# A change to a kernel

A Trainium2 kernel in raw Bass. Each change is traced through the code before it is run; then its result is given, and at the end why.

## The inputs

From the reference program:

~~~python
kernel_name = 'mk_vit_tower_d1_tok_img768_r4_48a25b'
~~~

The reference program's inputs, by name, type and shape:

~~~text
x: float32 [64, 3, 96, 96]
L0_tok_conv_w: float32 [192, 3, 16, 16]
L0_tok_conv_b: float32 [192]
L0_tok_pos_table: float32 [1024, 192]
L0_attn_Wq: float32 [192, 192]
L0_attn_Wk: float32 [192, 192]
L0_attn_bk: float32 [192]
L0_attn_Wv: float32 [192, 192]
L0_attn_bv: float32 [192]
L0_attn_gq: float32 [192]
L0_attn_gk: float32 [192]
L0_attn_Wo: float32 [192, 192]
L0_attn_bo: float32 [192]
L0_ffn_Ws: float32 [192, 9]
L0_ffn_bs: float32 [9]
L0_ffn_W1: float32 [9, 192, 768]
L0_ffn_b1: float32 [9, 768]
L0_ffn_W2: float32 [9, 768, 192]
L0_ffn_b2: float32 [9, 192]
~~~

## The kernel

This version passes the check below. Parts that the changes do not touch are left out, as marked.

~~~python
from contextlib import ExitStack
import concourse.bass as bass
from concourse import mybir
F32 = mybir.dt.float32
I32 = mybir.dt.int32
ALU = mybir.AluOpType
ACT = mybir.ActivationFunctionType
AX = mybir.AxisListType
P = 128
IMAGES, CHANNELS, SIDE = 64, 3, 96
PATCH = 16
GRID = SIDE // PATCH
SEQ = GRID * GRID
TOKENS = IMAGES * SEQ
TILES = TOKENS // P
D = 192
DB = D - P
PIXELS = CHANNELS * PATCH * PATCH
KC = PIXELS // P
HEADS, HD = 12, 16
HEADS_A = P // HD
TRIPLE = 3
# ... lines 23 to 29 stand in the diff
WCOLS = DFF + FH
EXPERTS = 9
EPS = 1e-5
HALF = P // 2
HALVES = (TOKENS + (EXPERTS - 1) * (HALF - 1)) // HALF
GROUPS = (HALVES + 1) // 2
SPLIT = (EXPERTS - 1) // 2
WHOLE = GROUPS - SPLIT
ROW = D + 2
ROW_PARTS = ((0, 2), (2, 8), (8, TILES))
BASES_FIRST = 12
FOUR = 4
FOURS = IMAGES // FOUR
FT = FOUR * SEQ
KEYS = SEQ // 2
KW = TRIPLE * KEYS
MB = 2 * FOUR
NP = 2 * MB
NS = NP * SEQ
NK = 2 * FOUR * P
XT_AT, PROJECT_AT, QKT_AT = 1, 2, 3
SPREAD_AT, SCORE_AT, WEIGH_AT = 5, 6, 7
WO_AT, XN2_AT, ROUTE_AT = 8, 9, 10
UP_AT, DOWN_AT = 17, 18
# ... lines 54 to 60 stand in the diff
ZERO_AT = 9
RING = 4
ROWS_RING = 8
TE = TILES * EXPERTS
POS_TABLE_SIDE = 32
CONSTS = {}
_at = 0
for _name, _n in (("ident", P), ("before", P), ("ones", P), ("first", EXPERTS), ("thresholds", TILES),
                  ("groups", GROUPS), ("keep", TE), ("heads_a", HEADS_A), ("heads_b", HEADS - HEADS_A),
                  ("parity", 2)):
    CONSTS[_name] = (_at, _at + _n)
    _at += _n
NCONST = _at
def at_step(s, first, count):
    return s - first if 0 <= s - first < count else None
def done_by(s, first, count):
    return max(0, min(s - first + 1, count))
# ... lines 78 to 81 left out
def placed(table, s, place):
    found = [t for t, at in table.items() if at == (s, place)]
    return found[0] if found else None
def placed_before(table, s, place=0):
    return len([t for t, at in table.items() if at < (s, place)])
TURNED = {}
for _s in range(STEPS):
    for _kind, _t in (("x", at_step(_s, XT_AT, TILES)), ("qk", at_step(_s, QKT_AT, TILES)),
                      ("y", placed(XN2_PLACE, _s, 0)), ("y", placed(XN2_PLACE, _s, 1))):
        if _t is not None:
            TURNED[_kind, _t] = len(TURNED) + 1
def vit_kernel(nc, patches, conv_w, conv_b, pos, w_qkv, w_o, gq, gk, w_router, w1, w1_rest, w2, b2, consts, ids, out):
# ... lines 94 to 96 left out
    with ExitStack() as ctx:
        def sb(name, cols, dt=F32):
            return ctx.enter_context(nc.sbuf_tensor(name, [P, cols], dt))
        def sem(name):
            return ctx.enter_context(nc.semaphore(name))
        def psum(name, banks=1):
            return ctx.enter_context(nc.psum_tensor(name, [P, banks * 512], F32))
        conv_bank, turn_bank, qk_bank, vo_bank = (psum(n) for n in ("conv_bank", "turn_bank", "qk_bank", "vo_bank"))
        score_banks = psum("score_banks", 2)
        up_banks = psum("up_banks", 2)
        def half(banks, g):
            return banks[:, g * 512:(g + 1) * 512]
        W1 = sb("W1", WCOLS)
        B1T = sb("B1T", EXPERTS * FC)
        B1R = [sb(f"B1R{i}", FC) for i in range(RING)]
        B1 = sb("B1", P)
        W2 = sb("W2", EXPERTS * FC * D)
        B2 = sb("B2", EXPERTS * D)
        H = sb("H", TILES * D)
# ... lines 116 to 122 stand in the diff
        KEEP1 = sb("KEEP1", TILES)
        SHARE = sb("SHARE", TILES)
        SLOT = sb("SLOT", TILES, I32)
        IDS = sb("IDS", TILES, I32)
        SLOT_ROWS = sb("SLOT_ROWS", 2 * GROUPS)
        GROUP_EXPERT = sb("GROUP_EXPERT", WHOLE + 2 * SPLIT, I32)
        THRESHOLDS = sb("THRESHOLDS", TILES)
        XN2 = sb("XN2", TILES * ROW)
        XN2T = sb("XN2T", TILES * 2 * P)
        HT = [sb(f"HT{i}", DFF) for i in range(2)]
        RT = sb("RT", 7 * TE)
        ZERO = sb("ZERO", ROW)
        def const(name, rows=P):
            a, b = CONSTS[name]
            return CST[0:rows, a:b]
# ... lines 138 to 145 left out
        PT = [cut(KC * P) for _ in range(2)]
        CW = cut(KC * D)
        WQKV = [cut(3 * D) for _ in range(2)]
        XN = [cut(D) for _ in range(2)]
        QKN = [cut(4 * P) for _ in range(2)]
# ... lines 151 to 153 left out
        VS = [cut(FOUR * TRIPLES * DB) for _ in range(2)]
        KR = [cut(NK) for _ in range(2)]
# ... lines 156 to 162 left out
        HTR = HT + [cut(DFF) for _ in range(2)]
        HB = [cut(DFF) for _ in range(2)]
# ... lines 165 to 171 left out
        GAIN = sb("GAIN", 4)
        HM = sb("HM", TRIPLE)
        PM = sb("PM", TRIPLE)
        PM2 = sb("PM2", TRIPLE)
        GM = sb("GM", 2 * TRIPLE)
        STH = sb("STH", 6)
        STH2 = sb("STH2", 6)
        STQK = sb("STQK", 12)
        MVH = [sb(f"MVH{i}", 2) for i in range(2)]
        MVH2 = [sb(f"MVH2{i}", 2) for i in range(2)]
        MVQK = [sb(f"MVQK{i}", 4) for i in range(2)]
# ... lines 183 to 193 left out
        LOG_COL = MB * SEQ
        def xn2_row(t):
            return XN2[:, t * ROW:(t + 1) * ROW]
        def xn2_turned(t):
            return XN2T[:, t * 2 * P:(t + 1) * 2 * P]
        def logits_of(t):
            s = ROUTE_PLACE[t][0]
            return half(score_banks, s % 2 if s >= LATE_AT else 0)[:, LOG_COL:LOG_COL + EXPERTS]
        def common_bank(t):
            return half(score_banks, t % 2) if t + DOWN_AT >= LATE_AT else half(up_banks, 0)
        def qk_of(t):
            return half(up_banks, 1) if t % 2 and t + PROJECT_AT < UP_AT else qk_bank
        def up_weights(n, h):
            return WUP[2 * (n - WHOLE) + h]
        def half_expert(n, h):
            at = WHOLE + 2 * (n - WHOLE) + h
            return GROUP_EXPERT[0:1, at:at + 1]
# ... lines 211 to 217 left out
        mixer_w_in = sem("mixer_w_in")
# ... lines 219 to 234 left out
        taken = sem("taken")
# ... lines 236 to 250 left out
        s_shifted = sem("s_shifted")
# ... lines 252 to 264 left out
        ffn_t_done = sem("ffn_t_done")
        ffn_xt = sem("ffn_xt")
        f1_done = sem("f1_done")
        gelu_done = sem("gelu_done")
        b1_in = sem("b1_in")
        b1_turned = sem("b1_turned")
        b1_ready = sem("b1_ready")
        w1_in = [sem(f"w1_in{i}") for i in range(RING)]
        b1_copied = sem("b1_copied")
        up_w_in = [sem(f"up_w_in{i}") for i in range(SPLIT)]
        down_w_copied = sem("down_w_copied")
        split_up_done = sem("split_up_done")
        split_biased = sem("split_biased")
# ... lines 278 to 283 stand in the diff
        log_exp = sem("log_exp")
        chosen = sem("chosen")
        ranks_done = sem("ranks_done")
        slots_ready = sem("slots_ready")
        groups_ready = sem("groups_ready")
        zeroed = sem("zeroed")
        packed_zeroed = sem("packed_zeroed")
        scattered = sem("scattered")
        xr_in = [sem(f"xr_in{i}") for i in range(ROWS_RING)]
        rows_tagged = sem("rows_tagged")
        slot_rows_in = sem("slot_rows_in")
        y_scaled = sem("y_scaled")
        y_added = [sem(f"y_added{i}") for i in range(RING)]
# ... lines 297 to 302 left out
        def _(sp):
            def load_rows(part):
                t0, t1 = ROW_PARTS[part]
                sp.dma_start(H[:, t0 * D:t1 * D], pos[:, t0 * D:t1 * D]).then_inc(pos_in[part], 16)
# ... lines 307 to 312 left out
            for rows, n in ((slice(0, P), P), (slice(P, D + 1), DB + 1)):
                w = WQKV[rows.start // P][0:n]
                sp.dma_start(w[:, 0:D], w_qkv[rows, 0:D]).then_inc(qkv_w_in, 16)
                sp.dma_start(w[:, D:D + P], w_qkv[rows, D + DB:2 * D]).then_inc(qkv_w_in, 16)
                sp.dma_start(w[:, D + P:2 * D], w_qkv[rows, D:D + DB]).then_inc(qkv_w_in, 16)
                sp.dma_start(w[:, 2 * D:3 * D], w_qkv[rows, 2 * D:3 * D]).then_inc(qkv_w_in, 16)
# ... lines 319 to 325 left out
            def load_v2(q):
# ... lines 327 to 333 left out
                for part in range(2):
                    for copy in range(TRIPLE):
                        row = part * DB + copy * KEYS
                        sp.dma_start(V2[q % 2][row:row + KEYS, :].rearrange("p (n d) -> p n d", n=FOUR),
                                     v_by_image[part * KEYS:(part + 1) * KEYS, q * FOUR:(q + 1) * FOUR, :]).then_inc(v2_in[q % 2], 16)
            def load_up(dst, e, landed):
                sp.dma_start(dst[:, 0:DFF], w1[:, bass.ds(e * DFF, DFF)]).then_inc(landed, 16)
                for g in range(2):
                    sp.dma_start(dst[g * DB:g * DB + DB, DFF:WCOLS],
                                 w1_rest[0:DB, bass.ds(e * DFF + g * FH, FH)]).then_inc(landed, 16)
            def load_down(e, landed):
                cols = slice(e * FC * D, (e + 1) * FC * D)
                sp.dma_start(W2[:, cols], w2[:, cols]).then_inc(landed, 16)
            def load_gains():
                sp.wait_ge(cleared, CLEARED)
                for j, g in enumerate((gq, gk)):
                    for t in range(TRIPLES):
                        b, c = t % 2, t // 2
                        sp.dma_start(GAIN[b * DB:b * DB + TW, 2 * j + c:2 * j + c + 1], g[t * TW:(t + 1) * TW]).then_inc(gains_in, 16)
            def load_mixer():
                for t in range(TRIPLES):
                    b, c = t % 2, t // 2
# ... lines 356 to 362 stand in the diff
            for s in range(STEPS):
                if s == 3:
                    load_rows(2)
                    load_gains()
                if s == 6:
                    load_mixer()
                if 2 <= s < TILES:
                    load_patch(s)
                kv, k2, ke = at_step(s, PROJECT_AT + 2, TILES), at_step(s, SPREAD_AT + 2, FOURS), at_step(s, 9, EXPERTS)
                if kv is not None:
                    store_v(kv)
                if k2 is not None:
                    load_v2(k2)
# ... lines 376 to 378 left out
                elif ke is not None:
# ... lines 380 to 394 left out
            def load_half_up(n, h):
                if n == WHOLE and h == 0:
                    sp.wait_ge(groups_ready, 2)
                    sp.wait_ge(kr_ready, FOURS)
                elif n == WHOLE + 2 and h == 0:
# ... lines 400 to 439 left out
        def _(pe):
            ident = const("ident")
            def conv(t):
# ... lines 443 to 449 left out
                for c in range(KC):
                    last = pe.matmul(conv_bank[:, 0:D], PT[t % 2][:, c * P:c * P + P], CW[:, c * D:c * D + D],
                                     start=c == 0, stop=c == KC - 1)
                last.then_inc(conv_done, 1)
            def transpose_tile(src, dst):
                pe.transpose(dst[:, 0:P], src[:, 0:P], ident)
                return pe.transpose(dst[0:DB, P:2 * P], src[:, P:D], ident)
            def turn_bank_free(kind, t):
                if TURNED[kind, t] > 1:
                    pe.wait_ge(taken, TURNED[kind, t] - 1)
# ... lines 460 to 465 left out
            def transpose_qk(t):
                pe.wait_ge(qk_normed, t + 1)
                turn_bank_free("qk", t)
                for j in range(4):
                    last = pe.transpose(turn_bank[:, j * P:j * P + P], QKN[t % 2][:, j * P:j * P + P], ident)
                last.then_inc(turned, 1)
# ... lines 472 to 475 left out
            def project(t):
                s = t + PROJECT_AT
                pe.wait_ge(taken, TURNED["x", t])
# ... lines 479 to 483 left out
                x, qk = XT[t % 2], qk_of(t)
                pe.matmul(qk[:, 0:2 * D], x[:, 0:P], WQKV[0][:, 0:2 * D], start=True, stop=False)
                pe.matmul(qk[:, 0:2 * D], x[0:DB + 1, P:2 * P], WQKV[1][0:DB + 1, 0:2 * D], start=False, stop=True).then_inc(qk_done, 1)
                if t >= 1:
                    pe.wait_ge(v_copied, t)
                if done_by(s - 1, WEIGH_AT, FOURS):
                    pe.wait_ge(o_copied, done_by(s - 1, WEIGH_AT, FOURS))
                pe.matmul(vo_bank[:, 0:D], x[:, 0:P], WQKV[0][:, 2 * D:3 * D], start=True, stop=False)
                pe.matmul(vo_bank[:, 0:D], x[0:DB + 1, P:2 * P], WQKV[1][0:DB + 1, 2 * D:3 * D], start=False, stop=True).then_inc(v_done, 1)
            def scores(q):
                pe.wait_ge(kr_ready, q + 1)
                if q >= 1:
# ... lines 496 to 501 stand in the diff
                        to = (n * 2 + c) * SEQ
                        m = c * FOUR + n
                        for b in range(2):
                            rows = slice(b * DB, b * DB + TW)
                            image = c * TOKENS + q * FT + n * SEQ
                            for part in range(2):
                                at = m * P + part * DB
                                last = pe.matmul(half(score_banks, b)[part * DB:part * DB + keys, to:to + SEQ],
                                                 KR[q % 2][rows, at:at + keys], QK[rows, image:image + SEQ], start=True, stop=True)
                last.then_inc(scores_done, 1)
            def weigh_v(q):
                s = q + WEIGH_AT
                pe.wait_ge(vs_ready, q + 1)
                pe.wait_ge(v_copied, done_by(s, PROJECT_AT, TILES))
                if q >= 1:
                    pe.wait_ge(o_copied, q)
                width = DB if q == 0 else TW
                for c in range(2):
                    for n in range(FOUR):
                        for b in range(2):
                            at = (n * TRIPLES + 2 * c + b) * DB
                            m = b * MB + n * 2 + c
                            col = O_COL + c * FT + n * SEQ
                            last = pe.matmul(vo_bank[b * DB:b * DB + width, col:col + SEQ], VS[q % 2][:, at:at + width],
                                             PR[q % 2][:, m * SEQ:(m + 1) * SEQ], start=True, stop=True)
                last.then_inc(pv_done, 1)
            def project_o(t):
                pe.wait_ge(o_copied, fours_for(t))
                if t == 0:
                    pe.wait_ge(mixer_w_in, 16 * 9)
                pe.wait_ge(h_added, done_by(WO_PLACE[t][0], 0, TILES))
                if t >= 1:
                    pe.wait_ge(h2_added, t)
                a, b = (QK[:, c * TOKENS + t * P:c * TOKENS + (t + 1) * P] for c in range(2))
                pe.matmul(conv_bank[:, 0:D], a[0:OROWS], WO[0:OROWS, 0:D], start=True, stop=False)
                pe.matmul(conv_bank[:, 0:D], b[0:OROWS + 1], WO[0:OROWS + 1, D:2 * D], start=False, stop=True).then_inc(w_done, 1)
            def route(t):
                s = ROUTE_PLACE[t][0]
                pe.wait_ge(taken, TURNED["y", t])
                if t >= 1:
                    pe.wait_ge(log_copied, t)
                if done_by(s - 1, SCORE_AT, FOURS):
                    pe.wait_ge(s_shifted, done_by(s - 1, SCORE_AT, FOURS))
                if s >= LATE_AT:
                    pe.wait_ge(y_used, s - DOWN_AT - 1)
# ... lines 547 to 553 stand in the diff
                    if guard is not None and at == 0:
                        pe.wait_ge(gelu_done, 2 * guard + 1 + g)
                    pe.matmul(half(banks, g)[:, at:at + P], w[:, c * P:c * P + P], x[:, 0:P],
                              start=at == 0, stop=False, skip_group_check=True)
            def up_rest(x, w, banks):
                for c in range(FC // 2):
                    at = c * P
                    for g in range(2):
                        rows = slice(g * DB, g * DB + DB)
                        last = pe.matmul(half(banks, g)[:, at:at + P], w[rows, DFF + at:DFF + at + P], x[rows, P:2 * P],
                                         start=False, stop=True, skip_group_check=True)
                        if c == FC // 2 - 1:
                            last.then_inc(f1_done, 1)
            def down(n, h, expert, to):
                for c in range(FC):
                    if c % (FC // 2) == 0:
                        pe.wait_ge(gelu_done, 2 * n + 1 + c // (FC // 2))
                    last = pe.matmul(to[:, 0:D], h[:, c * P:c * P + P], W2[:, bass.ds((expert * FC + c) * D, D)],
                                     start=c == 0, stop=c == FC - 1)
                last.then_inc(y_done, 1)
            def common_up(t):
# ... lines 575 to 578 left out
                elif t + DOWN_AT <= LATE_AT:
                    pe.wait_ge(y_used, t)
                pe.wait_ge(taken, TURNED["y", t])
                up_wide(t, xn2_turned(t), W1, up_banks, t - 1 if t >= 1 else None)
                up_rest(xn2_turned(t), W1, up_banks)
            def common_down(t):
                if t + DOWN_AT >= LATE_AT:
                    pe.wait_ge(s_shifted, FOURS)
                    pe.wait_ge(log_copied, placed_before(ROUTE_PLACE, t + DOWN_AT, 2))
# ... lines 588 to 597 left out
            def group_banks(n):
                return score_banks if n % 2 else up_banks
            def transpose_group(n):
# ... lines 601 to 603 left out
                elif n == 1:
                    pe.wait_ge(groups_ready, 1)
                transpose_tile(XF[n % ROWS_RING], vo_bank if n % 2 else turn_bank).then_inc(ffn_t_done, 1)
            def mixer(s, place):
                kr, kw, ky = (placed(table, s, place) for table in (ROUTE_PLACE, WO_PLACE, XN2_PLACE))
                if kr is not None:
                    route(kr)
                if kw is not None:
                    project_o(kw)
                if ky is not None:
                    transpose_xn2(ky)
            for s in range(LATE_AT):
                kc, kx, kp, kq = (at_step(s, a, TILES) for a in (0, XT_AT, PROJECT_AT, QKT_AT))
                ks, kv = at_step(s, SCORE_AT, FOURS), at_step(s, WEIGH_AT, FOURS)
                kr, kw, ky = (placed(table, s, 0) for table in (ROUTE_PLACE, WO_PLACE, XN2_PLACE))
                ku, kd = at_step(s, UP_AT, TILES), at_step(s, DOWN_AT, TILES)
                if kc is not None:
# ... lines 621 to 627 stand in the diff
                if kp is not None:
                    project(kp)
                if kq is not None:
                    transpose_qk(kq)
                if kw is not None:
                    project_o(kw)
                if s == B1_AT:
                    pe.wait_ge(b1_in, 16)
                    pe.transpose(half(up_banks, 0)[:, 0:EXPERTS * FC], B1[0:EXPERTS * FC, :],
                                 ident[0:EXPERTS * FC, 0:EXPERTS * FC]).then_inc(b1_turned, 1)
                if ku is not None:
                    common_up(ku)
                if ks is not None:
# ... lines 641 to 668 left out
            def split_narrow(n):
# ... lines 670 to 676 left out
                for h in range(2):
                    for c in range(FC // 2):
                        at = c * P
                        for b in range(2):
                            for g in range(2):
                                rows = slice(g * DB, g * DB + DB)
                                pe.matmul(half(banks, g)[b * HALF:(b + 1) * HALF, at + h * HALF:at + (h + 1) * HALF],
                                          up_weights(n, h)[rows, DFF + at + b * HALF:DFF + at + (b + 1) * HALF],
                                          x[rows, P + h * HALF:P + (h + 1) * HALF],
                                          start=h == 0 and c == 0, stop=False, skip_group_check=True)
            def split_wide(n):
                banks, x = group_banks(n), XTF[n % RING]
                for h in range(2):
                    for c in range(FC):
                        g, at = c // (FC // 2), c % (FC // 2) * P
                        for b in range(2):
                            last = pe.matmul(half(banks, g)[b * HALF:(b + 1) * HALF, at + h * HALF:at + (h + 1) * HALF],
                                             up_weights(n, h)[:, c * P + b * HALF:c * P + (b + 1) * HALF], x[:, h * HALF:(h + 1) * HALF],
                                             start=False, stop=True, skip_group_check=True)
                last.then_inc(split_up_done, 1)
# ... lines 697 to 701 left out
            def split_down(n):
# ... lines 703 to 706 left out
                to = qk_bank if n % 2 else conv_bank
                for c in range(FC):
                    for h in range(2):
                        w = WDOWN[n - WHOLE][:, c * D:(c + 1) * D] if h else W2[:, bass.ds((expert * FC + c) * D, D)]
                        last = pe.matmul(to[h * HALF:(h + 1) * HALF, 0:D], HTR[n % RING][:, c * P + h * HALF:c * P + (h + 1) * HALF],
                                         w, start=c == 0, stop=c == FC - 1)
                last.then_inc(y_done, 1)
# ... lines 714 to 736 left out
        def _(act):
            def copy_xt(t):
                act.wait_ge(turned, TURNED["x", t])
                if t >= 2:
                    act.wait_ge(v_done, t - 1)
                act.activation(XT[t % 2][:, 0:P], turn_bank[:, 0:P], ACT.Copy)
                act.activation(XT[t % 2][0:DB, P:2 * P], turn_bank[0:DB, P:2 * P], ACT.Copy).then_inc(taken, 1)
            def copy_twice(dst, src):
                act.activation(dst[:, 0:P], src[:, 0:P], ACT.Copy)
                act.activation(dst[0:DB, P:2 * P], src[0:DB, P:2 * P], ACT.Copy)
                return act.activation(dst[DB:P, P:2 * P], src[0:DB, P:2 * P], ACT.Copy)
            def copy_xn2(t):
                act.wait_ge(turned, TURNED["y", t])
                copy_twice(xn2_turned(t), turn_bank).then_inc(taken, 1)
            def copy_v(t):
# ... lines 752 to 754 left out
                act.activation(VST[t % 2], vo_bank[:, 0:D], ACT.Copy).then_inc(v_copied, 1)
            def copy_qk(t):
                act.wait_ge(turned, TURNED["qk", t])
                qk = QK[:, :].rearrange("p (j n) -> p j n", j=4)
                act.activation(qk[:, :, t * P:(t + 1) * P], turn_bank[:, 0:4 * P].rearrange("p (j n) -> p j n", j=4),
                               ACT.Copy).then_inc(taken, 1)
            def copy_o(q):
                act.wait_ge(pv_done, q + 1)
                o = QK[0:OROWS, 0:2 * TOKENS].rearrange("p (c n) -> p c n", c=2)
                act.activation(o[:, :, q * FT:(q + 1) * FT],
                               vo_bank[0:OROWS, O_COL:O_COL + 2 * FT].rearrange("p (c n) -> p c n", c=2),
                               ACT.Copy).then_inc(o_copied, 1)
            def exp_scores(q):
                act.wait_ge(s_shifted, q + 1)
                act.activation(PR[q % 2][:, 0:NS], PR[q % 2][:, 0:NS], ACT.Exp, scale=HD ** -0.5).then_inc(exp_done, 1)
            def gelu(n, h, b1, banks, guard):
                for g in range(2):
                    act.wait_ge(f1_done, 2 * n + 1 + g)
                    if guard is not None and g == 0:
                        act.wait_ge(y_done, guard + 1)
                    for c in range(FC // 2):
                        to = g * FH + c * P
                        bias = g * (FC // 2) + c
# ... lines 778 to 783 stand in the diff
                ku = at_step(s, UP_AT, TILES)
                ky, ky1 = (placed(XN2_PLACE, s, place) for place in range(2))
                if s == RANKS_AT:
                    act.wait_ge(log_shifted, 1)
# ... lines 788 to 793 stand in the diff
                    copy_v(kp)
                if kq is not None:
                    copy_qk(kq)
                if s == B1_AT:
                    act.wait_ge(b1_turned, 1)
                    act.activation(B1T[:, :], half(up_banks, 0)[:, 0:EXPERTS * FC], ACT.Copy).then_inc(b1_ready, 1)
                if ku is not None:
                    gelu(ku, HT[ku % 2], B1T, up_banks, ku - 2 if ku >= 2 else None)
                if kv is not None:
                    copy_o(kv)
                if s < LATE_AT and ky is not None:
                    copy_xn2(ky)
                if ky1 is not None:
# ... lines 807 to 818 left out
            for pair in two_by_two(0):
                for n in range(pair[0] + 2, min(pair[0] + 4, GROUPS)):
                    copy_group(n)
                for n in pair:
                    if n >= WHOLE:
                        split_gelu(n)
                    else:
                        act.wait_ge(b1_copied, n + 1)
                        gelu(TILES + n, HTR[n % RING], B1R[n % RING], score_banks if n % 2 else up_banks,
                             TILES + n - RING if n >= RING else (TILES - 1 if n < 2 else None))
        @block.vector
        def _(dve):
            def norm(dst, src, mv, rstd):
                return dve.tensor_scalar(dst, src, mv[:, 0:1], rstd, ALU.subtract, ALU.mult)
            for par in range(2):
                dve.memset(XT[par][DB:DB + 1, P:2 * P], 1.0).then_inc(set_up, 1)
                dve.memset(QKN[par][:, 0:P + OROWS], 0.0).then_inc(cleared, 1)
# ... lines 836 to 842 stand in the diff
            def normalise_x(t):
                dve.wait_ge(h_rstd, t + 1)
                if t >= 2:
                    dve.wait_ge(turned, TURNED["x", t - 2])
                    dve.wait_ge(h_plus_xn, t - 1)
                norm(XN[t % 2], H[:, t * D:(t + 1) * D], MVH[t % 2], RSH[t % 2][:, 0:1]).then_inc(xn_ready, 1)
            def normalise_qk(t):
                dve.wait_ge(qk_rstd, t + 1)
                if t >= 2:
                    dve.wait_ge(turned, TURNED["qk", t - 2])
                bank = qk_of(t)
                for j in range(2):
                    padded = QKN[t % 2][:, 2 * j * P:2 * (j + 1) * P].rearrange("p (t w) -> p t w", t=TRIPLES)[:, :, 0:TW]
                    last = norm(padded, bank[:, j * D:j * D + D].rearrange("p (t w) -> p t w", t=TRIPLES),
                                MVQK[t % 2][:, 2 * j:2 * j + 2], RSQK[t % 2][:, j:j + 1])
                last.then_inc(qk_normed, 1)
            def add_conv(t):
# ... lines 860 to 863 left out
                dve.tensor_tensor(h, conv_bank[:, 0:D], h, ALU.add).then_inc(h_added, 1)
# ... lines 865 to 870 left out
            def stats_qk(t):
                dve.wait_ge(qk_done, t + 1)
                bank = qk_of(t)
                for j in range(2):
                    last = dve.bn_stats(STQK[:, 6 * j:6 * j + 6], bank[:, j * D:j * D + D])
                last.then_inc(qk_stats, 1)
                dve.wait_ge(qk_stats, t + 1)
                ride(dve)
                for j in range(2):
                    last = dve.bn_aggr(MVQK[t % 2][:, 2 * j:2 * j + 2], STQK[:, 6 * j:6 * j + 6])
                last.then_inc(qk_aggr, 1)
            def shift_scores(q):
# ... lines 883 to 885 left out
                scored = score_banks[:, :].rearrange("p (b n) -> p b n", b=2)[:, :, 0:NS // 2]
# ... lines 887 to 890 left out
                dve.tensor_tensor(PR[q % 2][:, :].rearrange("p (b m q) -> p b m q", b=2, q=SEQ), scored,
                                  top.unsqueeze(3).to_broadcast([P, 2, MB, SEQ]), ALU.subtract).then_inc(s_shifted, 1)
            def denominators(q):
# ... lines 894 to 903 left out
                dve.tensor_tensor(R2[q % 2][:, :].rearrange("p (m b h) -> p b m h", b=2, h=TRIPLE),
                                  RC[:, :].rearrange("p (b m) -> p b m", b=2).unsqueeze(3).to_broadcast(shape),
                                  PM[:, :].unsqueeze(1).unsqueeze(1).to_broadcast(shape), ALU.mult).then_inc(denom, 1)
            def make_masks():
# ... lines 908 to 910 left out
                dve.tensor_tensor(HM[:, :], heads[:, 0:TRIPLE], heads[:, DB // HD:DB // HD + TRIPLE], ALU.add).then_inc(masks, 1)
                edges = CONSTS["before"][0]
                def before_edges(first):
                    at = edges + first
                    return CST[:, at:at + KW].rearrange("p (h k) -> p h k", k=KEYS)[:, :, 0]
                for to, first in ((PM, 0), (PM2, DB)):
                    dve.tensor_tensor(to[:, :], before_edges(first + KEYS), before_edges(first), ALU.subtract).then_inc(masks, 1)
                dve.tensor_scalar(THRESHOLDS[:, :], const("thresholds"), float(HALF), None, ALU.add).then_inc(masks, 1)
                dve.wait_ge(masks, 4)
                dve.tensor_tensor(PM[:, :], PM[:, :], PM2[:, :], ALU.add).then_inc(masks, 1)
                for c in range(2):
                    last = dve.tensor_scalar(GM[:, c * TRIPLE:(c + 1) * TRIPLE], HM[:, :], GAIN[:, c:c + 1],
                                             GAIN[:, 2 + c:3 + c], ALU.mult, ALU.mult)
                last.then_inc(gains_ready, 1)
            def add_o(t):
                dve.wait_ge(h_plus_xn, t + 1)
                dve.wait_ge(w_done, t + 1)
                h = H[:, t * D:(t + 1) * D]
                dve.tensor_tensor(h, conv_bank[:, 0:D], h, ALU.add).then_inc(h2_added, 1)
                dve.wait_ge(h2_added, t + 1)
                ride(dve)
                dve.bn_stats(STH2[:, :], h).then_inc(h2_stats, 1)
                dve.wait_ge(h2_stats, t + 1)
                ride(dve)
                dve.bn_aggr(MVH2[t % 2][:, :], STH2[:, :]).then_inc(h2_aggr, 1)
# ... lines 936 to 944 stand in the diff
            def add_common(t):
                if t == 0:
                    dve.wait_ge(expert_w_in, 16 * EXPERTS)
                dve.wait_ge(y_done, t + 1)
                bank = common_bank(t)
                dve.tensor_tensor(COMMON[:, :, t * (D // 2):(t + 1) * (D // 2)],
                                  bank[:, 0:D].rearrange("p (g n) -> p g n", g=2),
                                  B2[:, 0:D].rearrange("p (g n) -> p g n", g=2), ALU.add).then_inc(y_used, 1)
            steps = [0]
            def then(ins):
                steps[0] += 1
                ins.then_inc(rt, 1)
                dve.wait_ge(rt, steps[0])
# ... lines 958 to 963 left out
            def over_e(ap):
                return ap.unsqueeze(2).to_broadcast([P, TILES, EXPERTS])
            def over_t(ap):
                return ap.unsqueeze(1).to_broadcast([P, TILES, EXPERTS])
# ... lines 968 to 974 left out
            def choose():
                dve.wait_ge(log_copied, TILES)
                then(dve.reduce_max(top, by_tile(LOG[:, :]), axis=AX.X))
                dve.tensor_tensor(by_tile(shifted), by_tile(LOG[:, :]), over_e(top), ALU.subtract).then_inc(log_shifted, 1)
                then(dve.tensor_tensor(by_tile(scratch), by_tile(LOG[:, :]), over_e(top), ALU.is_equal))
# ... lines 980 to 982 left out
            def shares():
# ... lines 984 to 989 left out
                rows = XN2[:, :].rearrange("p (t w) -> p t w", w=ROW)
                dve.tensor_copy(rows[:, :, D], SHARE[:, :])
                dve.tensor_copy(rows[:, :, D + 1].bitcast(I32), IDS[:, :]).then_inc(rows_tagged, 1)
            def kept():
                then(dve.reciprocal(inverse, prob))
                then(dve.tensor_tensor(inverse, prob, inverse, ALU.mult))
                then(dve.tensor_scalar(keep, prob, -1.0, 1.0, ALU.mult, ALU.add))
                then(dve.tensor_tensor(inverse, inverse, keep, ALU.subtract))
                then(dve.tensor_tensor(inverse, inverse, is0, ALU.mult))
                then(dve.tensor_tensor(KEEP1[:, :], keep, inverse, ALU.add))
            def slots():
                dve.wait_ge(ranks_done, 1)
                then(dve.tensor_copy(by_expert(counts), qk_bank[:, 0:TE].rearrange("p (t e) -> p e t", e=EXPERTS)))
                then(dve.tensor_tensor_scan(running, const("keep"), counts, 0.0, ALU.mult, ALU.add))
# ... lines 1004 to 1007 left out
                then(dve.tensor_tensor(by_expert(scratch), tokens.unsqueeze(2).to_broadcast([P, EXPERTS, TILES]),
                                       THRESHOLDS[:, :].unsqueeze(1).to_broadcast([P, EXPERTS, TILES]), ALU.is_gt))
# ... lines 1010 to 1013 left out
                then(dve.tensor_tensor_scan(ends, const("ones")[:, 0:EXPERTS], whole, 0.0, ALU.mult, ALU.add))
# ... lines 1015 to 1017 left out
                then(dve.tensor_tensor_scan(single_ends, const("ones")[:, 0:EXPERTS], single, 0.0, ALU.mult, ALU.add))
                then(dve.tensor_tensor(beyond, single_ends, single, ALU.subtract))
                then(dve.scalar_tensor_tensor(out=beyond, in0=ends, scalar=2.0, in1=beyond, op0=ALU.mult, op1=ALU.add))
                dve.tensor_scalar(beyond, beyond, -float(HALF), float(HALF * (2 * GROUPS - 1)), ALU.mult, ALU.add)
                then(dve.tensor_tensor(by_tile(rank), conv_bank[:, 0:TE].rearrange("p (t e) -> p t e", e=EXPERTS),
                                       before.rearrange("p (e t) -> p t e", t=TILES), ALU.add))
                then(dve.tensor_tensor(by_tile(left_over), by_tile(rank), over_t(covered), ALU.is_ge))
                dve.tensor_tensor(by_tile(rank), by_tile(rank), over_t(first_row), ALU.add)
                then(dve.tensor_tensor(by_tile(left_over), by_tile(left_over), over_t(beyond), ALU.mult))
                then(dve.tensor_tensor(rank, rank, left_over, ALU.add))
# ... lines 1028 to 1030 left out
                then(dve.tensor_tensor(top, top, pick, ALU.add))
                dve.tensor_copy(SLOT[:, :], top).then_inc(slots_ready, 1)
            def group_experts():
                cmp = GCMP[0:1, :].rearrange("p (g e) -> p g e", e=EXPERTS)
                then(dve.tensor_tensor(cmp, per_e(1)[0:1, :].unsqueeze(1).to_broadcast([1, GROUPS, EXPERTS]),
                                       const("groups", 1).unsqueeze(2).to_broadcast([1, GROUPS, EXPERTS]), ALU.is_le))
# ... lines 1037 to 1039 left out
            def half_experts():
# ... lines 1041 to 1045 left out
                both = SMALL[0:1, 8 * TILES + WHOLE:8 * TILES + GROUPS].unsqueeze(2).to_broadcast([1, SPLIT, 2])
                def by_group(ap):
                    return ap.rearrange("p (n h) -> p n h", h=2)
                then(dve.tensor_scalar(least, single_ends, -1.0, float(2 * SPLIT - 1), ALU.mult, ALU.add))
                then(dve.tensor_tensor(cmp, least.unsqueeze(1).to_broadcast(shape),
                                       const("groups", 1)[:, 0:2 * SPLIT].unsqueeze(2).to_broadcast(shape), ALU.is_ge))
# ... lines 1052 to 1055 left out
                then(dve.tensor_tensor(own, own, apart, ALU.add))
# ... lines 1057 to 1063 left out
            def base(t):
                if t >= 4:
                    dve.wait_ge(out_stored[t % 4], 16 * (t // 4))
                dve.scalar_tensor_tensor(out=BASE[t % 4].rearrange("p (g n) -> p g n", g=2),
                                         in0=COMMON[:, :, t * (D // 2):(t + 1) * (D // 2)], scalar=KEEP1[:, t:t + 1],
                                         in1=H[:, t * D:t * D + D].rearrange("p (g n) -> p g n", g=2),
                                         op0=ALU.mult, op1=ALU.add).then_inc(base_ready, 1)
            def mixer(s, place):
                kr, kw = (placed(table, s, place) for table in (ROUTE_PLACE, WO_PLACE))
                if kr is not None:
                    copy_logits(kr)
                if kr == TILES - 1:
# ... lines 1076 to 1079 left out
            for s in range(LATE_AT):
                kx, kq, kc, kp = (at_step(s, a, TILES) for a in (XT_AT, QKT_AT, 0, PROJECT_AT))
                ks, kv = at_step(s, SCORE_AT, FOURS), at_step(s, WEIGH_AT, FOURS)
                kw, kr = placed(WO_PLACE, s, 0), placed(ROUTE_PLACE, s, 0)
                kd = at_step(s, DOWN_AT, TILES)
                if kx is not None:
                    normalise_x(kx)
                if kq is not None:
                    normalise_qk(kq)
                if kd is not None:
                    add_common(kd)
                if kv is not None:
                    denominators(kv)
                if s == SPREAD_AT - 1:
# ... lines 1094 to 1100 stand in the diff
                if kw is not None:
                    add_o(kw)
                if ks is not None:
                    shift_scores(ks)
                if kw is not None:
                    normalise_x2(kw)
            bases = [0]
            for s in range(LATE_AT, STEPS):
                if s == RANKS_AT:
                    shares()
                    slots()
                mixer(s, 0)
                mixer(s, 1)
# ... lines 1114 to 1130 left out
            def add_b1(n):
                banks = (score_banks if n % 2 else up_banks)[:, :].rearrange("p (g w) -> p g w", g=2)[:, :, 0:FH]
                for h in range(2):
# ... lines 1134 to 1139 left out
                    last = dve.tensor_tensor(HB[n % 2].rearrange("p (g c k) -> p g c k", g=2, k=P)[:, :, :, h * HALF:(h + 1) * HALF],
                                             banks.rearrange("p g (c k) -> p g c k", k=P)[:, :, :, h * HALF:(h + 1) * HALF],
                                             bias.unsqueeze(3).to_broadcast([P, 2, FC // 2, HALF]), ALU.add)
                last.then_inc(split_biased, 1)
            def add_group(n):
# ... lines 1145 to 1153 left out
                for (rows, _), expert in zip(parts, experts):
                    last = dve.tensor_tensor(y[rows], bank[rows, 0:D], B2[rows, bass.ds(expert * D, D)], ALU.add)
                last.then_inc(y_used, 1)
# ... lines 1157 to 1178 left out
        def _(pool):
# ... lines 1180 to 1184 left out
            for kr in KR:
                pool.memset(kr[:, 0:NK].rearrange("p (m w) -> p m w", w=DB)[:, :, KW:DB], 0.0)
            def add_bias(t0, t1):
                h = H[:, t0 * D:t1 * D].rearrange("p (t d) -> p t d", d=D)
                pool.tensor_tensor(h, h, CB[:, :].unsqueeze(1).to_broadcast([P, t1 - t0, D]), ALU.add).then_inc(h_set, 1)
            pool.wait_ge(pos_in[0], 32)
            add_bias(0, 2)
            def inverse_root(var, eps_in, to, counted, eps_done, half_power, done, t):
                pool.wait_ge(counted, t + 1)
                ride(pool)
                pool.tensor_scalar(eps_in, var, EPS, None, ALU.add).then_inc(eps_done, 1)
                pool.wait_ge(eps_done, t + 1)
                pool.tensor_tensor(to, eps_in, half_power, ALU.pow).then_inc(done, 1)
            def add_x(t):
                pool.wait_ge(xn_ready, t + 1)
                h = H[:, t * D:(t + 1) * D]
                pool.tensor_tensor(h, h, XN[t % 2], ALU.add).then_inc(h_plus_xn, 1)
            def spread(q):
                pool.wait_ge(taken, TURNED["qk", tiles_for(q) - 1])
# ... lines 1204 to 1207 left out
                for c in range(2):
                    keys = QK[:, (2 + c) * TOKENS + q * FT:(2 + c) * TOKENS + (q + 1) * FT].rearrange("p (n k) -> p n k", k=KEYS)
                    shape = [P, 2 * FOUR, TRIPLE, KEYS]
                    last = pool.tensor_tensor(KR[q % 2][:, c * NK // 2:(c + 1) * NK // 2].rearrange("p (n w) -> p n w", w=DB)[:, :, 0:KW].rearrange("p n (h k) -> p n h k", k=KEYS),
                                              keys.unsqueeze(2).to_broadcast(shape),
                                              GM[:, c * TRIPLE:(c + 1) * TRIPLE].unsqueeze(1).unsqueeze(3).to_broadcast(shape), ALU.mult)
                last.then_inc(kr_ready, 1)
            def share(q):
                pool.wait_ge(denom, 3 * q + 3)
                pool.wait_ge(v2_in[q % 2], 16 * 2 * TRIPLE * (q // 2 + 1))
                if q == 0:
                    pool.wait_ge(cleared, CLEARED)
                if q >= 2:
                    pool.wait_ge(pv_done, q - 1)
                pool.tensor_tensor(VS[q % 2][:, :].rearrange("p (m w) -> p m w", w=DB)[:, :, 0:TW].rearrange("p m (h d) -> p m h d", d=HD),
                                   V2[q % 2][:, :].rearrange("p (m h d) -> p m h d", h=TRIPLE, d=HD),
                                   R2[q % 2][:, :].rearrange("p (m h) -> p m h", h=TRIPLE).unsqueeze(3).to_broadcast([P, NP, TRIPLE, HD]),
                                   ALU.mult).then_inc(vs_ready, 1)
            for s in range(STEPS):
                kc, kx, kp = (at_step(s, a, TILES) for a in (0, XT_AT, PROJECT_AT))
                kv, kk = at_step(s, WEIGH_AT, FOURS), at_step(s, SPREAD_AT, FOURS)
# ... lines 1229 to 1244 left out
                if t < TILES:
                    for part in (1, 2):
                        if t == ROW_PARTS[part][0]:
                            pool.wait_ge(pos_in[part], 16)
                    add_bias(t, t + 2)
                if s == ZERO_AT:
                    pool.wait_ge(zeroed, 3)
                    pool.dma_start(packed.rearrange("(g p) d -> p g d", p=P),
                                   ZERO[:, :].unsqueeze(1).to_broadcast([P, GROUPS, ROW])).then_inc(packed_zeroed, 16)
# ... lines 1254 to 1263 left out
            for n in range(GROUPS):
                pool.wait_ge(y_scaled, n + 1)
                ride(pool)
                pool.indirect_dma_start(out, bass.IndirectOffsetOnAxis(ap=SLOT_ROWS[:, 2 * n + 1:2 * n + 2].bitcast(I32), axis=0),
                                        YR[n % RING], None, bounds_check=TOKENS - 1, oob_is_err=False,
                                        compute_op=ALU.add).then_inc(y_added[n % RING], 16)
def _consts(np):
# ... lines 1271 to 1274 left out
    put("ident", np.eye(P))
# ... lines 1276 to 1286 left out
def _position_rows(np):
    edges = np.arange(1.0 / POS_TABLE_SIDE, 1.0, 1.0 / POS_TABLE_SIDE, dtype=np.float32)
    at = np.searchsorted(edges, np.arange(0.0, 1.0 - 1e-06, 1.0 / GRID, dtype=np.float32), side="right")
    return (at[:, None] * POS_TABLE_SIDE + at).reshape(-1)
def kernel(**inputs):
# ... lines 1292 to 1294 left out
    g = {k: np.asarray(v) for k, v in inputs.items()}
# ... lines 1296 to 1306 left out
    arrays = {
# ... lines 1308 to 1315 left out
        "w_router": with_row(g["L0_ffn_Ws"], g["L0_ffn_bs"]),
# ... lines 1317 to 1323 left out
    arrays = {f"in_{k}": np.ascontiguousarray(v) for k, v in arrays.items()}
    nc = _bacc.Bacc("TRN2", target_bir_lowering=False, num_devices=1)
    args = [nc.dram_tensor(k, v.shape, mybir.dt.from_np(v.dtype), kind="ExternalInput").ap() for k, v in arrays.items()]
# ... lines 1327 to 1330 left out
~~~

## The check

Each version is built for the chip and then run in the instruction-level simulator with its race detector on. The run must end, and the outputs must be finite and agree with the reference within bounds. A version can fail by a data race, a semaphore race, a deadlock, NaN or inf, wrong values, a read of memory that it has not written, or a refusal by the build. The simulator fills memory that was never written with NaN and refuses most reads of bytes that still belong to an earlier tile.

## Change 1, to the kernel above

~~~diff
--- before.py
+++ after.py
@@ -23,7 +23,7 @@
 TRIPLES = HEADS // TRIPLE
 TW = TRIPLE * HD
 OROWS = P - HD
-CLEARED = 10
+CLEARED = 11
 DFF = 768
 FC = DFF // P
 FH = DFF // 2
@@ -54,7 +54,13 @@
 LATE_AT = 23
 WO_PLACE = {t: (t + WO_AT, 0) for t in range(TILES)} | {16: (23, 1), 17: (24, 0)}
 XN2_PLACE = {t: (t + XN2_AT, 0) for t in range(TILES)} | {16: (24, 1), 17: (25, 0)}
+BATCH = 4
+BATCHES = 3
+BATCHED = BATCH * BATCHES
+QUARTER = P // 4
+BATCH_AT = {k: BATCH * k + BATCH - 1 + ROUTE_AT for k in range(BATCHES)}
 ROUTE_PLACE = {t: (t + ROUTE_AT, 0) for t in range(TILES)} | {15: (24, 1), 16: (25, 0), 17: (25, 1)}
+ROUTE_PLACE |= {t: (BATCH_AT[t // BATCH] + 1, 0) for t in range(BATCHED)}
 RANKS_AT = 26
 STEPS = DOWN_AT + TILES
 B1_AT = 10
@@ -116,7 +122,8 @@
         QK = sb("QK", 4 * TOKENS)
         CST = sb("CST", NCONST)
         WO = sb("WO", 2 * D)
-        WR = sb("WR", 2 * EXPERTS)
+        WR = sb("WR", 2 * QUARTER)
+        LT = sb("LT", P)
         BS = sb("BS", EXPERTS)
         NEGHALF = sb("NEGHALF", 2)
         LOG = sb("LOG", TE)
@@ -278,6 +285,8 @@
         y_done = sem("y_done")
         y_used = sem("y_used")
         router_done = sem("router_done")
+        batch_done = sem("batch_done")
+        batch_copied = sem("batch_copied")
         log_copied = sem("log_copied")
         rt = sem("rt")
         log_shifted = sem("log_shifted")
@@ -356,7 +365,7 @@
                     sp.dma_start(WO[b * DB:b * DB + TW, c * D:(c + 1) * D], w_o[t * TW:(t + 1) * TW]).then_inc(mixer_w_in, 16)
                 sp.dma_start(WO[OROWS:OROWS + 1, D:2 * D], w_o[D:D + 1]).then_inc(mixer_w_in, 16)
                 sp.dma_start(WR[:, 0:EXPERTS], w_router[0:P]).then_inc(mixer_w_in, 16)
-                sp.dma_start(WR[0:DB, EXPERTS:2 * EXPERTS], w_router[P:D]).then_inc(mixer_w_in, 16)
+                sp.dma_start(WR[0:DB, QUARTER:QUARTER + EXPERTS], w_router[P:D]).then_inc(mixer_w_in, 16)
                 sp.dma_start(BS[:], w_router[D:D + 1].to_broadcast([P, EXPERTS])).then_inc(mixer_w_in, 16)
                 sp.dma_start(IDS[:], ids).then_inc(mixer_w_in, 16)
                 sp.dma_start(B1[0:EXPERTS * FC, :], w1_rest[DB:DB + 1, :].rearrange("o (n p) -> (o n) p", p=P)).then_inc(b1_in, 16)
@@ -496,6 +505,8 @@
                     pe.wait_ge(s_shifted, q)
                 if placed_before(ROUTE_PLACE, q + SCORE_AT, 1):
                     pe.wait_ge(log_copied, placed_before(ROUTE_PLACE, q + SCORE_AT, 1))
+                if q + SCORE_AT >= BATCH_AT[0]:
+                    pe.wait_ge(batch_copied, len([k for k, at in BATCH_AT.items() if at <= q + SCORE_AT]))
                 keys = DB if q == 0 else KW
                 for c in range(2):
                     for n in range(FOUR):
@@ -547,7 +558,26 @@
                 x = xn2_turned(t)
                 to = logits_of(t)
                 pe.matmul(to, x[:, 0:P], WR[:, 0:EXPERTS], start=True, stop=False)
-                pe.matmul(to, x[0:DB, P:2 * P], WR[0:DB, EXPERTS:2 * EXPERTS], start=False, stop=True).then_inc(router_done, 1)
+                pe.matmul(to, x[0:DB, P:2 * P], WR[0:DB, QUARTER:QUARTER + EXPERTS], start=False, stop=True).then_inc(router_done, 1)
+            def batch_bank():
+                return half(score_banks, 0)[:, LOG_COL:LOG_COL + P]
+            def route_batch(k):
+                pe.wait_ge(taken, TURNED["y", BATCH * k + BATCH - 1])
+                if done_by(BATCH_AT[k] - 1, SCORE_AT, FOURS):
+                    pe.wait_ge(s_shifted, done_by(BATCH_AT[k] - 1, SCORE_AT, FOURS))
+                if k >= 1:
+                    pe.wait_ge(log_copied, BATCH * k)
+                for part in range(2):
+                    rows = P if part == 0 else DB
+                    for i in range(BATCH):
+                        last = pe.matmul(batch_bank()[i * QUARTER:(i + 1) * QUARTER], WR[0:rows, part * QUARTER:(part + 1) * QUARTER],
+                                         xn2_turned(BATCH * k + i)[0:rows, part * P:(part + 1) * P], start=part == 0, stop=part == 1)
+                last.then_inc(batch_done, 1)
+            def turn_batch(k):
+                pe.wait_ge(batch_copied, k + 1)
+                if done_by(BATCH_AT[k], SCORE_AT, FOURS):
+                    pe.wait_ge(s_shifted, done_by(BATCH_AT[k], SCORE_AT, FOURS))
+                pe.transpose(batch_bank(), LT[:, :], ident).then_inc(router_done, BATCH)
             def up_wide(n, x, w, banks, guard):
                 for c in range(FC):
                     g, at = c // (FC // 2), c % (FC // 2) * P
@@ -621,7 +651,12 @@
                     conv(kc)
                 if kd is not None:
                     common_down(kd)
-                if kr is not None:
+                for k, at in BATCH_AT.items():
+                    if s == at:
+                        route_batch(k)
+                    elif s == at + 1:
+                        turn_batch(k)
+                if kr is not None and kr >= BATCHED:
                     route(kr)
                 if kx is not None:
                     transpose_xn(kx)
@@ -778,6 +813,9 @@
                         last = act.activation(h[:, to:to + P], half(banks, g)[:, c * P:c * P + P], ACT.Gelu,
                                               bias=b1[:, bias:bias + 1])
                     last.then_inc(gelu_done, 1)
+            def copy_batch(k):
+                act.wait_ge(batch_done, k + 1)
+                act.activation(LT[:, :], half(score_banks, 0)[:, LOG_COL:LOG_COL + P], ACT.Copy).then_inc(batch_copied, 1)
             for s in range(STEPS):
                 kx, kp, kq = (at_step(s, a, TILES) for a in (XT_AT, PROJECT_AT, QKT_AT))
                 ks, kv = at_step(s, SCORE_AT, FOURS), at_step(s, WEIGH_AT, FOURS)
@@ -788,6 +826,9 @@
                     act.activation(RT[:, 3 * TE:4 * TE], RT[:, 2 * TE:3 * TE], ACT.Exp).then_inc(log_exp, 1)
                 if s >= LATE_AT and ky is not None:
                     copy_xn2(ky)
+                for k, at in BATCH_AT.items():
+                    if s == at:
+                        copy_batch(k)
                 if kx is not None:
                     copy_xt(kx)
                 if kp is not None:
@@ -836,7 +877,7 @@
                 dve.memset(QKN[par][:, P + OROWS:P + OROWS + 1], 1.0).then_inc(cleared, 1)
                 dve.memset(QKN[par][:, P + OROWS + 1:4 * P], 0.0).then_inc(cleared, 1)
                 dve.memset(VS[par][:, :], 0.0).then_inc(cleared, 1)
-            for t in (GAIN, WO):
+            for t in (GAIN, WO, WR):
                 dve.memset(t[:, :], 0.0).then_inc(cleared, 1)
             dve.wait_ge(cleared, CLEARED)
             dve.wait_ge(h_set, 1)
@@ -936,9 +977,15 @@
             def normalise_x2(t):
                 dve.wait_ge(h2_rstd, t + 1)
                 norm(xn2_row(t)[:, 0:D], H[:, t * D:(t + 1) * D], MVH2[t % 2], RSH2[t % 2][:, 0:1]).then_inc(xn2_ready, 1)
+            def copy_batch_logits(k):
+                if k == 0:
+                    dve.wait_ge(mixer_w_in, 16 * 9)
+                t = BATCH * k
+                dve.wait_ge(router_done, t + BATCH)
+                turned_logits = half(score_banks, 0)[:, LOG_COL:LOG_COL + P].rearrange("p (t e) -> p t e", e=QUARTER)[:, :, 0:EXPERTS]
+                dve.tensor_tensor(LOG[:, t * EXPERTS:(t + BATCH) * EXPERTS].rearrange("p (t e) -> p t e", e=EXPERTS), turned_logits,
+                                  BS[:, :].unsqueeze(1).to_broadcast([P, BATCH, EXPERTS]), ALU.add).then_inc(log_copied, BATCH)
             def copy_logits(t):
-                if t == 0:
-                    dve.wait_ge(mixer_w_in, 16 * 9)
                 dve.wait_ge(router_done, t + 1)
                 dve.tensor_tensor(LOG[:, t * EXPERTS:(t + 1) * EXPERTS], logits_of(t), BS[:, :],
                                   ALU.add).then_inc(log_copied, 1)
@@ -1094,7 +1141,10 @@
                     make_masks()
                 if kc is not None:
                     add_conv(kc)
-                if kr is not None:
+                for k, at in BATCH_AT.items():
+                    if s == at + 1:
+                        copy_batch_logits(k)
+                if kr is not None and kr >= BATCHED:
                     copy_logits(kr)
                 if kp is not None:
                     stats_qk(kp)
~~~

### Trace

1. Hunks in order.
   - `CLEARED` goes from 10 to 11.
   - `BATCH`, `BATCHES`, `BATCHED`, `QUARTER` and `BATCH_AT` are added, and `ROUTE_PLACE` is overwritten for t below 12.
   - SBUF: `WR` grows to 64 columns and `LT` of 128 columns is new.
   - Semaphores `batch_done` and `batch_copied` are new.
   - The second `WR` load moves to columns 32 to 40.
   - `scores` gains a wait on `batch_copied`.
   - `route` reads the moved columns; `route_batch` and `turn_batch` are new on TensorE, in bank 0 of `score_banks`.
   - The PE loop calls both and keeps `route(kr)` only for `kr >= BATCHED`.
   - `copy_batch` is new on ScalarE and is called at each `BATCH_AT` step.
   - `WR` joins the zeroing memsets.
   - `copy_batch_logits` is new on VectorE and takes over the `mixer_w_in` wait from `copy_logits`.
   - The DVE loop calls it and filters `copy_logits(kr)` the same way.

2. Constants. SEQ = 36, TOKENS = 2304, TILES = 18, FOURS = 16, BATCHED = 12, QUARTER = 32. `BATCH_AT` = {0: 13, 1: 17, 2: 21}. LOG_COL = 8*36 = 288, so `batch_bank()` spans columns 288 to 415, inside the 512 of a bank and past the 288 score columns.

3. Does `cleared` reach 11? Each `par` gives three QKN memsets and one VS memset, 8 in all. GAIN, WO and WR add 3. The total is 11. The WR loads are issued at s == 6 on sp, after `load_gains` at s == 3 waited `cleared` for `CLEARED`, so the memset cannot land over the weights. Columns 9 to 31 and 41 to 63 hold zeros.

4. Are the matmuls of `route_batch` legal? The stationary operand is [128 or 64, 32], the moving one [128 or 64, 128], and the output [32, 128] at partitions 0, 32, 64, 96. On trn2 the Trainium skill's PSUM page makes a start clear the bits of one bank in the written quadrants. The four open groups sit in four different quadrants, so none clears another. After part 1 all 128 partitions by 128 columns are written. `LT` is therefore full before the transpose reads it.

5. Batch 0, s = 13. PE waits `taken` for tile y3, turned at step 12, and `s_shifted` ≥ done_by(12, 6, 16) = 7. ScalarE waits `batch_done` ≥ 1, reads the bank and raises `batch_copied` to 1. `scores(7)`, at the same step, waits `batch_copied` ≥ 1 before writing bank 0. Its `placed_before(ROUTE_PLACE, 13, 1)` is 0. No reader overlaps a writer here.

6. s = 14. `turn_batch(0)` waits `batch_copied` ≥ 1 and `s_shifted` ≥ 8, then adds 4 to `router_done`. DVE waits `router_done` ≥ 4 and adds 4 to `log_copied`. `scores(8)` waits `log_copied` ≥ placed_before(14, 1) = 4, met by a copy whose transpose was issued earlier on PE. The add of 4 on a compute instruction differs from the printed increments of 1. The skill's overview lists compute semaphores as incrementing by 1, but shows no refusal message for another amount. This leaves a small doubt about the build.

7. Is `LT` overwritten too early? `copy_batch(1)` waits `batch_done` ≥ 2, raised by `route_batch(1)`. That follows a wait of `log_copied` ≥ 4, which depends on the first transpose having finished. Ordered.

8. Does DVE read the right layout? After the transpose, partition = token and column = 32*i + e. The view `"p (t e) -> p t e"` with e=32, cut to 9, picks tile i. The LOG slice of 36 columns matches.

9. Last batch: `route_batch(2)` at s = 21, `turn_batch(2)` at s = 22. Which tiles sit at (22, 0)? The overwrite puts 8, 9, 10 and 11 there. Tile 12 keeps its own entry, (12 + ROUTE_AT, 0) = (22, 0). Five tiles share one place.

10. What does `placed` give? `found = [t for t, at in table.items() if at == (s, place)]`, then `found[0]`. Both `|` and `|=` replace values for existing keys without moving them, so the keys run 0 to 17 and `found[0]` is 8. Hence kr = 8 at s = 22 on PE, and `if kr is not None and kr >= BATCHED` is false. `route(12)` is not issued there. Can another place issue it? `mixer` looks up `(s, place)` in the late steps from 23 on, where tile 12 has no entry. Tile 12 is routed nowhere in the printed code.

11. DVE makes the same lookup, `kr = placed(ROUTE_PLACE, s, 0)` = 8, so `copy_logits(12)` is skipped too. Earlier collisions do no harm: at s = 14 and 18 the tile that once stood there (4 or 8) is itself moved to a later batch.

12. Follow the counts. After the batches `router_done` = 12 and `log_copied` = 12. At (23, 0) `placed` gives 13. `route(13)` runs `if t >= 1: pe.wait_ge(log_copied, t)`, which needs 13. The DVE call `copy_logits(13)` runs `dve.wait_ge(router_done, t + 1)`, which needs 14. PE holds at 12 of 13 and DVE at 12 of 14, and neither can raise the other's count. `common_down(5)` at s = 23 also asks for `log_copied` ≥ placed_before(23, 2) = 14.

13. Could left-out late code rescue it? `choose` waits `log_copied` ≥ TILES = 18. The printed increments supply 12 plus at most 5 for tiles 13 to 17, which is 17. The hang stands whatever the late order is.

14. Could something fail earlier? SBUF grows by 128 + 46 columns, about 0.7 KiB per partition, and the total cannot be formed from the printed lines. Steps 4 to 8 show no race before step 22.

15. Weighing: the skipped tile 12 starves `log_copied` on every schedule, and the engines stop at step 23, before any output. The increment by 4 and the unseen space total are lesser doubts about the build. The forecast is a deadlock.

Verdict before the run: it deadlocks (chance of passing: 3 in 100).

### Result

The version deadlocked.

~~~text
DeadlockException: Deadlock detected!
simulate(): machine quiescent with 9 timeline(s) still parked — deadlock:
  Core 0: PE waits for DVE, DVE waits for PE.
  Core 0: PE is stuck at I-2579 (EventSemaphore, just before kernel.py:560): log_copied (Sem181) is 12 and must be >= 13. DVE I-6579 (TensorTensor, kernel.py:990) would add 1, but DVE is stuck at it; 4 more instructions would add to it.
  Core 0: DVE is stuck at I-6579 (TensorTensor, kernel.py:990): router_done (Sem178) is 12 and must be >= 14. PE I-2581 (Matmult, kernel.py:561) would add 1, but comes 2 instructions after I-2579, where PE is stuck; 4 more instructions would add to it.
  Core 0: ACT is stuck at I-5359 (Activation, kernel.py:780): turned (Sem124) is 50 and must be >= 51. PE I-2590 (Matmult, kernel.py:465) would add 1, but comes 8 instructions after I-2579, where PE is stuck; 3 more instructions would add to it.
  Core 0: PL is stuck at I-8250 (EventSemaphore, just before kernel.py:1245): h2_aggr (Sem154) is 15 and must be >= 16. DVE I-6588 (BNStatsAggregate, kernel.py:976) would add 1, but comes 6 instructions after I-6579, where DVE is stuck; 2 more instructions would add to it.
  Core 0: SP is stuck at I-313 (TensorLoad, kernel.py:402): groups_ready (Sem188) is 0 and must be >= 1. DVE I-6702 (TensorScalarPtr, kernel.py:1085) would add 1, but comes 
~~~

## Trying a fix

Steps 9 to 12 already found this fault. `placed` returns 8 for (22, 0), the new batch filter drops it, and tile 12 is never routed, which leaves `log_copied` at 12 of 13 for PE and `router_done` at 12 of 14 for DVE. The lookup must yield 12.

~~~diff
--- before.py
+++ after.py
@@ -88,5 +88,5 @@
 def placed(table, s, place):
     found = [t for t, at in table.items() if at == (s, place)]
-    return found[0] if found else None
+    return found[-1] if found else None
 def placed_before(table, s, place=0):
     return len([t for t, at in table.items() if at < (s, place)])
~~~

Keys run from 0 to 17, so the last match at (22, 0) is 12. At 14 and 18 it is 3 and 7, still filtered; single matches elsewhere stay the same. `route(12)` now waits at step 22 for `log_copied` of 12, raised by the batch copy whose transpose precedes it on PE. The DVE work before that copy needs only earlier PE work in the printed lines. A left-out wait or a later hidden fault is the remaining risk. Chance of passing: 87 in 100.

The patched version passed the check.

The pass confirms that `found[-1]` gets tile 12 routed and copied, so 12 batched tiles and 6 single ones bring `log_copied` to 18. The patch cures the fault, though no chip ran it. All three batches stay. Five tiles still share (22, 0), and the lookup now relies on the single tile having the last key there.

## Why change 1 failed

The rule comes from the code: `placed` yields one tile per place, and the waits count tiles in order. Before the change each routed tile had a place of its own, so `found[0]` lost none. A chip was not run on the failing version, but every remaining instruction that would raise either semaphore comes after one of the two waits in its engine's order, so it would hang too.

The trace in hindsight. The forecast was right, and by the real cause. Steps 9, 10 and 12 decided it and hold. Step 13's limit of 17 also agrees with the message: one blocked increment plus "4 more instructions" on top of 12. The result settles the two build doubts. The increment of 4 was accepted and the SBUF space sufficed, because the version reached the simulator. The pass of the patched version bears on step 14 as well: the check reported no second fault behind the deadlock.

To carry over. When a schedule table that is looked up one item per place gets several items moved onto one place, list every item at each new place, the unmoved ones included. Then check that each item is still issued once, and that the increments add up to the counts awaited.
